# A change to a kernel

A Trainium2 kernel in raw Bass. Each change is traced through the code before it is run; then its result is given, and at the end why.

## The inputs

From the reference program:

~~~python
kernel_name = 'mk_conv_preact_d2_conv_nchw128_r2_3a5c0e'
~~~

The reference program's inputs, by name, type and shape:

~~~text
x: float32 [8, 64, 80, 80]
L0_conv_w_off: float32 [18, 64, 3, 3]
L0_conv_b_off: float32 [18]
L0_conv_w_conv: float32 [64, 64, 3, 3]
L0_conv_b_conv: float32 [64]
L1_conv_gamma: float32 [64]
L1_conv_beta: float32 [64]
L1_conv_w1: float32 [128, 64]
L1_conv_b1: float32 [128]
L1_conv_w2: float32 [64, 128]
L1_conv_b2: float32 [64]
~~~

## The kernel

This version passes the check below. Parts that the changes do not touch are left out, as marked.

~~~python
import itertools
from contextlib import ExitStack
import numpy as np
import concourse.bass as bass
from concourse import mybir
F32 = mybir.dt.float32
BF16 = mybir.dt.bfloat16
F16 = mybir.dt.float16
I32 = mybir.dt.int32
ALU = mybir.AluOpType
ACT = mybir.ActivationFunctionType
AX = mybir.AxisListType
N_IMG, C, H, W = 8, 64, 80, 80
PAIRS = N_IMG // 2
PX = H * W
P = 2 * C
# ... lines 17 to 19 left out
WP = W + 2
HP = H + 2
BAND = 8
BANDS = H // BAND
LAST = PAIRS * BANDS
BPX = BAND * W
TILES = BPX // 128
# ... lines 27 to 32 left out
IMG_ENTRIES = W + PX
X0 = W + 1
# ... lines 35 to 38 left out
AHEAD = 64
# ... lines 40 to 42 left out
PIECE = PX // PIECES
PART = 4
LN_SHIFT = 2.0 ** 30
XBUFS = PAIRS
RING = 3
HALF_NT = NT // 2
ZRING = 3
# ... lines 50 to 57 left out
def constants():
# ... lines 59 to 65 left out
    for j in range(4):
        for dy in range(3):
            for part in (0, C):
                sel[part + PART * (3 * j + dy):part + PART * (3 * j + dy) + 3, dy, j] = 1.0
# ... lines 70 to 89 left out
    put("order", h[:, None] * SPR + np.arange(SPR))
    j = np.arange(GEN)
    put("lower", np.tile((j[None, :] < j[:, None]).reshape(1, -1) * 1.0, (P, 1)))
    return c
class Chain:
    def __init__(self, eng, sem):
        self.eng, self.sem, self.n = eng, sem, 0
    def link(self, ins):
        ins.then_inc(self.sem, 1)
        self.n += 1
        self.eng.wait_ge(self.sem, self.n)
A_LEAD, D_LAG = 12, 14
NORM_IN = A_LEAD + 1
NORM_X1 = BANDS + 2
STAT_SLOTS = (-17, -16, -15, -15)
# ... lines 105 to 112 stand in the diff
    q, rest = divmod(s - offset, BANDS)
    return q if rest == 0 and 0 <= q < PAIRS else None
def program(nc, x_d, w_off_d, b_off_d, w_conv_d, b_conv_d, gamma_d, beta_d, w1_d, b1_d, w2_d, b2_d, const_d, tables, sums, kmap_d, out_d):
    with ExitStack() as ctx:
        def sb(name, shape, dt=F32):
            return ctx.enter_context(nc.sbuf_tensor(name, shape, dt))
        def sem(name):
            return ctx.enter_context(nc.semaphore(name))
        cst = sb("cst", [P, N_CONST])
        def const(name, rows=P):
            a, b = _COLS[name]
            return cst[0:rows, a:b]
        off_lhs = sb("off_lhs", [P, P])
        selz_h = sb("selz_h", [P, 12], F16)
        b_off_raw = sb("b_off_raw", [P, 2 * TAPS])
        conv_lhs = sb("conv_lhs", [P, 2, TAPS, C], F16)
        conv_scale = sb("conv_scale", [P, 4])
        ident_h = sb("ident_h", [P, P], F16)
# ... lines 131 to 138 left out
        xb = [sb(f"xb{k}", [P, X0 + PX + 2 * W]) for k in range(XBUFS)]
# ... lines 140 to 145 left out
        zband = sb("zband", [P, 2, BAND, WP], F16)
        zmoved = sb("zmoved", [P, (ZRING * BAND + 2) * W], F16)
        zeros_h = sb("zeros_h", [P, W], F16)
# ... lines 149 to 152 left out
        wsplit = sb("wsplit", [P, TILES, 2, 2, C], F16)
        wring = sb("wring", [P, 2, RING * BAND + 2, WP], F16)
        xd = sb("xd", [P, 42, 42])
        up = sb("up", [P, BAND, 42])
        hsum = up[:].rearrange("p h w -> p (h w)")[:, 0:BAND * (W // 2)]
        s_band = sb("s_band", [P, BPX], BF16)
        q_band = sb("q_band", [P, BPX], BF16)
        raw = xb[PAIRS - 1]
        at = 0
        w_off_raw = raw[:, at:at + 2 * TAPS * TAPS]
        at += 2 * TAPS * TAPS
        conv_raw = raw[:, at:at + C * TAPS]
        at += C * TAPS
        conv_dup = raw[0:C, at:at + 2 * C * TAPS]
        at += 2 * C * TAPS
# ... lines 168 to 173 stand in the diff
        svs = sb("svs", [P, 2, 28])
        sa = sb("sa", [P, 24])
        b1_gain = sb("b1_gain", [P, 2, 2])
        pos = sb("pos", [P, HALF_NT * 2, 2])
        cell = sb("cell", [P, HALF_NT * 2, 2])
        tent = sb("tent", [P, 2, HALF_NT * 2, 2])
        ent = sb("ent", [P, HALF_NT * 2])
        kmap_px = sb("kmap_px", [H, W, 2])
        kmap = kmap_px[:].rearrange("p w i -> p i w")
        counts_b = sb("counts_b", [P, 2])
        seg = sb("seg", [H, 7, SPR])
        segi = sb("segi", [H, 2, 2, SPR])
        place = sb("place", [H, 2, SPR], F16)
        inside = sb("inside", [P, 4, SLOTS])
        mm = sb("mm", [H, 12])
# ... lines 189 to 195 left out
        hot = prod[0:H].rearrange("p j w -> p (j w)").bitcast(F16)[:, 0:SPR * NSEG].rearrange("p (s n) -> p s n", n=NSEG)
# ... lines 197 to 212 left out
        def windows(dy):
            return bass.AP(patch[:].tensor, patch[:, 0, dy, 0:1].offset,
# ... lines 215 to 217 left out
        def band_of(buf, b):
            return buf[:, X0 + b * BPX:X0 + (b + 1) * BPX]
        def chunk_of(buf, b, k):
            return buf[:, X0 + (2 * b + k) * CPX:X0 + (2 * b + k + 1) * CPX]
        ps = ctx.enter_context(nc.psum_tensor("ps", [P, 8, 512], F32))
        flat = ps[:, :, :].rearrange("p b n -> p (b n)")
        TURN, CONV, TWO, FFN, SMALL = 0, 2, 4, 6, 7
        c_in = sem("c_in"); w_in = sem("w_in")
        setup_dve = sem("setup_dve"); setup_pe = sem("setup_pe"); ready = sem("ready")
        pool_zero = sem("pool_zero"); table_zero = sem("table_zero")
# ... lines 228 to 233 left out
        z_ps = sem("z_ps"); z_high = sem("z_high"); z_sb = sem("z_sb")
        t_ps = sem("t_ps"); tok_ok = sem("tok_ok")
        tok_out = [sem(f"tok_out{k}") for k in range(2)]
        z_shift = [sem(f"z_shift{k}") for k in range(2)]
        off_ps = sem("off_ps"); pos_ok = sem("pos_ok"); idx_ok = sem("idx_ok")
# ... lines 239 to 257 left out
        def _(sp):
            sp.dma_start(cst[:, :], const_d).then_inc(c_in, 16)
            def load_x(q):
                for k in range(PIECES):
                    sp.dma_start(xb[q % XBUFS][:, X0 + k * PIECE:X0 + (k + 1) * PIECE], x_d[q][:, k * PIECE:(k + 1) * PIECE])\
                      .then_inc(x_in[q % XBUFS][k], 16)
            load_x(0)
            for half in range(2):
                sp.dma_start(w_off_raw[half * C:(half + 1) * C, :].rearrange("c (o t) -> c o t", t=TAPS),
                             w_off_d.rearrange("o c a b -> c o (a b)")).then_inc(w_in, 16)
                sp.dma_start(conv_raw[half * C:(half + 1) * C, :],
                             w_conv_d.rearrange("o c a b -> o (c a b)")).then_inc(w_in, 16)
                sp.dma_start(w1_raw[:, half, :], w1_d).then_inc(w_in, 16)
                for k, v in enumerate((b_conv_d, gamma_d, beta_d, None, b2_d)):
                    if v is not None:
                        sp.dma_start(vec[half * C:(half + 1) * C, k:k + 1],
                                     v.rearrange("(c a) -> c a", a=1)).then_inc(w_in, 16)
# ... lines 275 to 281 stand in the diff
                    sp.dma_start(tables[q][a:a + W, 0:C], zero_rows[:, :]).then_inc(table_zero, 16)
                    sp.dma_start(tables[q][a + PX:a + PX + W, C:2 * C], zero_rows[:, :]).then_inc(table_zero, 16)
            def store_tokens(i):
                q, b = divmod(i, BANDS)
                sp.wait_ge(tok_ok, AHEAD + i + 1)
                for im in range(2):
                    for dy in range(2):
                        first = im * IMG_ENTRIES + W - dy * W + b * BPX
                        sp.dma_start(tables[q][first:first + BPX, dy * C:(dy + 1) * C].rearrange("(t p) c -> p t c", p=P),
                                     tok[:, i % 2, :, im, :]).then_inc(tok_out[i % 2], 16)
# ... lines 292 to 297 stand in the diff
                if b % ZRING == ZRING - 1:
                    copies.append((0, BAND - 1, 1))
                sp.wait_ge(z_sb, AHEAD + i + 1)
                sp.wait_ge(off_ps, AHEAD + (i if b == 0 else i - 1))
                for to, first, rows in copies:
                    for dx in range(3):
                        sp.dma_start(zmoved[dx:P - 16:PART, to * W:(to + rows) * W].rearrange("p (h w) -> p h w", w=W),
                                     zband[dx:P - 16:PART, u, first:first + rows, dx:dx + W]).then_inc(z_shift[u], 16)
                if b == 0:
                    sp.dma_start(zmoved[0:P - 16, 0:W], zeros_h[0:P - 16, :]).then_inc(z_shift[u], 16)
                if b == BANDS - 1:
                    sp.dma_start(zmoved[0:P - 16, (at + BAND) * W:(at + BAND + 1) * W], zeros_h[0:P - 16, :]).then_inc(z_shift[u], 16)
            def store_sums(i):
                q, b = divmod(i, BANDS)
                sp.wait_ge(m_sb, AHEAD + 2 * i + 2)
                if b == 0 and q:
                    sp.wait_ge(maps_in, 16 * 4 * q)
                for k in (2, 1, 0):
                    sp.dma_start(sums[k][:, b * BPX:(b + 1) * BPX], m_band[32 * k:32 * k + 2, :]).then_inc(m_out, 16)
            def store_y(i):
                q, b = divmod(i, BANDS)
                u = i % 2
                sp.wait_ge(y_ok, AHEAD + 2 * i + 2)
                sp.dma_start(out_d[q][:, b * BPX:(b + 1) * BPX], e_band[:, u]).then_inc(y_out[u], 16)
            def load_maps(q):
                sp.wait_ge(m_out, AHEAD + 16 * 3 * BANDS * (q + 1))
                for kind in range(3):
                    sp.dma_start(maps[:, kind], sums[kind].rearrange("i (h w) -> h i w", w=W)).then_inc(maps_in, 16)
                sp.dma_start(below[0:H - 1], sums[1][:, W:PX].rearrange("i (h w) -> h i w", w=W)).then_inc(maps_in, 16)
            def store_counts(q):
                sp.wait_ge(kmap_ok, q + 1)
                sp.dma_start(kmap_d.rearrange("(h w) i -> h (w i)", w=W), kmap_px[:].rearrange("p w i -> p (w i)")).then_inc(kmap_out, 16)
            def special(q):
                sp.wait_ge(lst_ok, q + 1)
                runs_here = sp.value_load(runs[0:1, 0:1], min_val=1, max_val=NSEG // SLOTS)
                before = sp.value_load(runs[0:1, 1:2], min_val=0, max_val=NSEG // SLOTS * PAIRS)
                sp.wait_ge(kmap_out, 16 * (q + 1))
                with sp.Fori(0, runs_here) as i:
                    for slot in range(SLOTS):
                        px = sp.value_load(lst[0:1, bass.ds(i * SLOTS + slot, 1)], min_val=0, max_val=PX - SEG)
                        if slot == 0:
                            sp.wait_ge(r_done, AHEAD + before + i)
                        sp.dma_start(counts_b[slot * SEG:(slot + 1) * SEG, :], kmap_d[bass.ds(px, SEG), :]).then_inc(counts_in, 16)
            for s in range(FIRST_SLOT, END_SLOT):
                a, m = inside_all(s + A_LEAD), inside_all(s - D_LAG)
                if s == -10:
                    load_x(1)
                if s == 0:
# ... lines 346 to 364 stand in the diff
        @block.gpsimd
        def _(pool):
            for counter in (d_ok, z_ps, t_ps, wtok_ok, z_sb, z_high, tok_ok, w_sb, w_ps, x1_ok, m_ps, m_sb, feat_ok, h_sb, f_ps, y_ok, e_ok,
                            r_done, conv_ps, off_ps, *tok_out, m_out, *z_shift, *y_out):
                pool.sem_inc(counter, AHEAD)
            nc.gpsimd.memset(zero_rows[:, :], 0.0).then_inc(pool_zero, 1)
# ... lines 371 to 381 stand in the diff
            for n in range(LAST):
                q, b, u = n // BANDS, n % BANDS, n % 2
                if b == 0:
                    for k in range(2):
                        pool.wait_ge(tok_out[k], AHEAD + 16 * 4 * pair_rows(q, k))
                if b % 5 == 0:
                    pool.wait_ge(idx_ok, 2 * q + b // 5 + 1)
                pool.wait_ge(wtok_ok, AHEAD + n - 1)
                for t in range(TILES):
                    for im in range(2):
                        pool.indirect_dma_start(gat[:, u, t, im, :], None, tables[q][:, :],
                                                bass.IndirectOffsetOnAxis(ap=idx_i[:, b * TILES + t, im:im + 1], axis=0))\
                            .then_inc(gat_in[u], 16)
        @block.scalar
        def _(act):
# ... lines 397 to 403 stand in the diff
                nc.scalar.activation(dst, mid, ACT.Exp, scale=-0.5).then_inc(taken, 1)
            def normalised(i):
                q, b = divmod(i, BANDS)
                act.wait_ge(norm_a, q + 1)
                act.wait_ge(z_ps, AHEAD + i)
                act.wait_ge(t_ps, AHEAD + i)
                nc.scalar.activation(g_band[:, :], band_of(xb[q], b), ACT.Identity,
                                     bias=sa[:, 8:9], scale=sa[:, 7:8]).then_inc(g_ok, 1)
            def tokens(i):
                act.wait_ge(t_ps, AHEAD + i + 1)
                act.wait_ge(tok_out[i % 2], AHEAD + 16 * 4 * (i // 2))
                nc.scalar.activation(tok[:, i % 2].rearrange("p t i c -> p (t i c)"), flat[:, TURN * 512:TURN * 512 + BPX],
                                     ACT.Copy).then_inc(tok_ok, 1)
            def partial_sums(i):
                act.wait_ge(z_ps, AHEAD + i + 1)
                act.wait_ge(z_shift[i % 2], AHEAD + 16 * shifts_before(i, i % 2))
                act.wait_ge(z_sb, AHEAD + i)
                nc.scalar.activation(zband[:, i % 2, :, 1:1 + W], ps[:, TWO:TWO + 2, 0:CPX].rearrange("p k (r w) -> p k r w", w=W),
                                     ACT.Copy).then_inc(z_high, 1)
            def high_part(n):
                u = n % 2
                act.wait_ge(corners_ok, n + 1)
                act.wait_ge(w_ps, AHEAD + n)
                nc.scalar.activation(wsplit[:, :, :, 0, :].rearrange("p t i c -> p (t i) c"),
                                     gat[:, u].rearrange("p t i (k c) -> p (t i) k c", k=2)[:, :, 0, 0:C],
# ... lines 429 to 434 stand in the diff
                image = flat[:, TURN * 512:TURN * 512 + BPX].bitcast(F16).rearrange("p (i h w) -> p i h w", i=2, w=W)
                if n % RING == 0 and b > 0:
                    nc.scalar.activation(wring[:, :, 0, 1:1 + W], wring[:, :, RING * BAND, 1:1 + W], ACT.Copy)
                    nc.scalar.activation(wring[:, :, RING * BAND + 1, 1:1 + W], image[:, :, 0, :], ACT.Copy)
                nc.scalar.activation(wring[:, :, at:at + BAND, 1:1 + W], image, ACT.Copy).then_inc(w_sb, 1)
            def features(i):
                q, b = divmod(i, BANDS)
                u, sv = i % 2, svs[:, q % 2]
                src = band_of(xb[q], b)
                act.wait_ge(norm_b, q + 1)
                act.wait_ge(x1_ok, AHEAD + i + 1)
                act.wait_ge(m_ps, AHEAD + 2 * i)
                nc.scalar.activation(s_band[:, :], src, ACT.Sign, bias=sv[:, 8:9], scale=sv[:, 7:8])
                nc.scalar.activation(q_band[:, :], src, ACT.Square, bias=sv[:, 8:9], scale=sv[:, 7:8])
                act.wait_ge(d_ok, AHEAD + i + 1)
# ... lines 450 to 456 left out
                q = i // BANDS
                act.wait_ge(bias_ok, q + 1)
                act.wait_ge(h_ps, 2 * i + k + 1)
                act.wait_ge(f_ps, AHEAD + 2 * i + k - 1)
                for im in range(2):
                    ins = nc.scalar.activation(hid[:, k, im, :], ps[:, TWO + im, 0:CPX], ACT.Relu, bias=b1_gain[:, q % 2, im:im + 1])
                ins.then_inc(h_sb, 1)
            def own_term(i):
                q, b = divmod(i, BANDS)
                u, sv = i % 2, svs[:, q % 2]
                act.wait_ge(norm_b, q + 1)
                act.wait_ge(x1_ok, AHEAD + i + 1)
                act.wait_ge(y_out[u], AHEAD + 16 * (i // 2))
                nc.scalar.activation(e_band[:, u, :], band_of(xb[q], b), ACT.Identity,
                                     bias=sv[:, 24:25], scale=sv[:, 23:24]).then_inc(e_ok, 1)
# ... lines 472 to 478 stand in the diff
                before = act.value_load(runs[0:1, 1:2], min_val=0, max_val=NSEG // SLOTS * PAIRS)
                with act.Fori(0, runs_here) as i:
                    batch = before + i
                    px = []
                    for slot in range(SLOTS):
                        px.append(act.value_load(lst[0:1, bass.ds(i * SLOTS + slot, 1)], min_val=0, max_val=PX - SEG))
                        if slot == 0:
                            act.wait_ge(r_done, AHEAD + before + i)
                        act.wait_ge(lst_ok, q + 1)
                        ins = nc.scalar.activation(patch[:, slot], x[:, bass.ds(px[slot] + X0 - W - 1, 3 * W)].rearrange(
                            "p (r w) -> p r w", w=W)[:, :, 0:SEG + 2], ACT.Identity, bias=sv[:, 8:9], scale=sv[:, 7:8])
                    ins.then_inc(r_act, 1)
                    act.wait_ge(r_dve, batch * 6 + 1)
                    for dy in range(3):
                        ins = nc.scalar.activation(split_pixels(gsq[:, 3 * dy:3 * dy + 3]), windows(dy), ACT.Square)
# ... lines 494 to 541 left out
        def _(v):
# ... lines 543 to 550 left out
            def next_stats(q, first, end):
                for n in range(first, end):
                    v.wait_ge(x_in[q][(n * STAT) // PIECE], 16)
                    ins = nc.vector.bn_stats(stats_a[:, n * 6:(n + 1) * 6], xb[q][:, X0 + n * STAT:X0 + (n + 1) * STAT])
# ... lines 555 to 576 left out
            def setup_offsets():
# ... lines 578 to 580 left out
                for im in range(2):
                    a = slice(im * C, (im + 1) * C)
                    for part in range(2):
                        columns = off_lhs[a, part * C:part * C + 12 * PART].rearrange("p (j a b) -> p j a b", j=4, b=PART)
# ... lines 585 to 595 left out
                link(nc.vector.tensor_copy(selz_h[:, :], const("selz")))
                link(nc.vector.tensor_copy(place[:].rearrange("p a n -> p (a n)"), const("place", H)))
                nc.vector.tensor_tensor(b_both, b_conv, b2, ALU.add).then_inc(ready, 1)
            def late_setup():
                link(nc.vector.tensor_copy(ident_h[:, :], const("ident")))
                link(nc.vector.tensor_reduce(conv_scale[:, 0:1], conv_raw[:, :], AX.X, ALU.max))
                link(nc.vector.tensor_reduce(conv_scale[:, 1:2], conv_raw[:, :], AX.X, ALU.min))
                link(nc.vector.scalar_tensor_tensor(out=conv_scale[:, 0:1], in0=conv_scale[:, 1:2], scalar=-1.0, in1=conv_scale[:, 0:1],
                                                    op0=ALU.mult, op1=ALU.max))
                link(nc.vector.tensor_scalar(conv_scale[:, 2:3], conv_scale[:, 0:1], 1e-30, 1.0 / 256, ALU.max, ALU.mult))
                link(nc.vector.reciprocal(conv_scale[:, 3:4], conv_scale[:, 2:3]))
                dup = conv_dup[:, :].rearrange("p (t a c) -> p t a c", t=TAPS, a=2)
                for a in range(2):
                    ins = nc.vector.tensor_scalar(dup[:, :, a, :], conv_raw[0:C, :].rearrange("p (c t) -> p t c", t=TAPS),
                                                  conv_scale[0:C, 3:4], None, ALU.mult)
                ins.then_inc(ready, 1)
                v.wait_ge(setup_pe, 3)
                turned = flat[:, 0:TAPS * C]
                link(nc.vector.tensor_copy(conv_lhs[:, 0].rearrange("p t c -> p (t c)"), turned))
# ... lines 615 to 620 stand in the diff
                low = zband[C:P, i % 2, :, 1:1 + W].rearrange("p (k r) w -> p k r w", k=2)
                nc.vector.tensor_tensor(low, ps[C:P, TWO:TWO + 2, 0:CPX].rearrange("p k (r w) -> p k r w", w=W), low,
                                        ALU.subtract).then_inc(z_sb, 1)
            def positions(i):
                b = i % BANDS
                t0 = b % (BANDS // 2) * TILES
                v.wait_ge(off_ps, AHEAD + i + 1)
                offs = ps[:, FFN, 0:4 * TILES].rearrange("p (t i o) -> p t i o", i=2, o=2)
                for im in range(2):
                    ins = nc.vector.scalar_tensor_tensor(
                        out=pos[:, 2 * t0:2 * (t0 + TILES), :].rearrange("p (t i) o -> p t i o", i=2)[:, :, im], in0=offs[:, :, im],
                        scalar=1.0 / TAPS, in1=grid_b[:, b * TILES:(b + 1) * TILES, :], op0=ALU.mult, op1=ALU.add)
                ins.then_inc(pos_ok, 1)
                v.wait_ge(pos_ok, i + 1)
            def indices(q, half):
# ... lines 636 to 650 left out
                for dx in range(2):
                    for dy in range(2):
                        ins = nc.vector.tensor_tensor(wgt[:, 2 * t0:2 * (t0 + HALF_NT), 2 * dx + dy], tent[:, dx, :, 0], tent[:, dy, :, 1],
                                                      ALU.mult)
                        if dx + dy < 2:
# ... lines 656 to 658 left out
            def weighted(n, half):
# ... lines 660 to 663 left out
                at = b * 2 * TILES + TILES * half
                wb = wgt[:, at:at + TILES, :].rearrange("p t k -> p (t k)").unsqueeze(2).broadcast_to([P, 4 * TILES, C])
# ... lines 666 to 678 left out
            def residual(n):
# ... lines 680 to 683 left out
                xs = band_of(xb[q % XBUFS], b).rearrange("p (k n) -> p k n", k=2)
                nc.vector.scalar_tensor_tensor(out=xs, in0=ps[:, CONV:CONV + 2, 0:CPX], scalar=conv_scale[:, 2:3], in1=xs,
                                               op0=ALU.mult, op1=ALU.add).then_inc(x1_ok, 1)
            def measure(n):
                q, b = n // BANDS, n % BANDS
                x = xb[q % XBUFS]
# ... lines 690 to 694 left out
            def downsample(i):
                q, b = divmod(i, BANDS)
                img = band_of(xb[q], b).rearrange("p (n b) -> p n b", b=2)
                link(nc.vector.tensor_tensor(hsum, img[:, :, 0], img[:, :, 1], ALU.add))
                hs = hsum.rearrange("p (h a w) -> p h a w", a=2, w=W // 2)
                rows = xd[:, b * (BAND // 2) + 1:(b + 1) * (BAND // 2) + 1, :]
# ... lines 701 to 730 left out
            def norm_bias(q):
                v.wait_ge(gain_ps, q + 1)
                nc.vector.tensor_scalar(b1_gain[:, q % 2, :], ps[:, FFN:FFN + 2, 0], b1, None, ALU.add).then_inc(bias_ok, 1)
            def difference(i):
# ... lines 735 to 737 left out
                half = b * (BAND // 2)
                for a in range(2):
                    link(nc.vector.scalar_tensor_tensor(
                        out=upr[:, :, a, :], in0=xd[:, half + 1:half + 1 + BAND // 2, :], scalar=3.0,
                        in1=xd[:, half + 2 * a:half + 2 * a + BAND // 2, :], op0=ALU.mult, op1=ALU.add))
# ... lines 743 to 747 left out
                nc.vector.scalar_tensor_tensor(out=d_band[:, u, :], in0=d_band[:, u, :], scalar=-1.0 / 64,
                                               in1=band_of(xb[q], b), op0=ALU.mult, op1=ALU.add).then_inc(d_ok, 1)
            def output(i, k):
# ... lines 751 to 754 left out
                nc.vector.tensor_tensor(y, ps[:, FFN, 0:CPX], y, ALU.add).then_inc(y_ok, 1)
# ... lines 756 to 834 left out
            def special(q):
                x, sv = xb[q], svs[:, q % 2]
                runs_here = v.value_load(runs[0:1, 0:1], min_val=1, max_val=NSEG // SLOTS)
                before = v.value_load(runs[0:1, 1:2], min_val=0, max_val=NSEG // SLOTS * PAIRS)
                with v.Fori(0, runs_here) as i:
# ... lines 840 to 846 left out
                    starts = [v.value_load(lst[0:1, bass.ds(i * SLOTS + slot, 1)], min_val=0, max_val=PX - SEG) for slot in range(SLOTS)]
# ... lines 848 to 851 left out
                    nc.vector.tensor_scalar(inside[:, 1], px0, float(PX - W), None, ALU.is_lt)
                    nc.vector.tensor_scalar(inside[:, 2], col0, 0.0, None, ALU.is_gt)
                    rlink(nc.vector.tensor_scalar(inside[:, 3], col0, float(W - SEG), None, ALU.is_lt))
                    for n, dy in enumerate((0, 2)):
                        edge = patch[:, :, dy, :]
                        ins = nc.vector.tensor_tensor(edge, edge, inside[:, n].unsqueeze(2).broadcast_to([P, SLOTS, SEG + 2]), ALU.mult)
                    rlink(ins)
                    for n, dx in ((2, 0), (3, SEG + 1)):
                        edge = patch[:, :, :, dx]
# ... lines 861 to 864 left out
                    for dy in range(3):
                        ins = nc.vector.tensor_tensor(split_pixels(prod[:, 3 * dy:3 * dy + 3, :]), windows(dy),
# ... lines 867 to 871 left out
                    dots = ps[:, FFN, 0:2 * GEN]
                    rlink(nc.vector.tensor_copy(rn[:, 5].rearrange("p j i -> p (j i)"), dots))
                    nc.vector.tensor_scalar(rn[:, 0].rearrange("p j i -> p (j i)"), ps[:, FFN, 2 * GEN:4 * GEN], 1e-24, None,
# ... lines 875 to 908 left out
                    for dy, bank in enumerate((0, 1, TWO)):
                        ins = nc.vector.tensor_tensor(split_pixels(prod[:, 3 * dy:3 * dy + 3, :]),
                                                      split_pixels(ps[:, bank, 0:3 * P].rearrange("p (j w) -> p j w", w=P)), windows(dy),
                                                      ALU.mult)
                        if dy == 2:
# ... lines 914 to 916 left out
                    v.wait_ge(r_dve, batch * 6 + 6)
                    for slot in range(SLOTS):
                        part = slice(slot * SEG, (slot + 1) * SEG)
                        v.wait_ge(lst_ok, q + 1)
                        ins = nc.vector.scalar_tensor_tensor(out=agg1[:, part], in0=x[:, bass.ds(starts[slot] + X0, SEG)], scalar=b_both,
                                                             in1=agg0[:, part], op0=ALU.add, op1=ALU.add)
                    rlink(ins)
                    assert k_own[0] == LINKS, k_own
                    v.wait_ge(r_pe, batch * 4 + 4)
                    nc.vector.tensor_tensor(y_sp[:, :], ps[:, TWO, 0:P], agg1[:, :], ALU.add).then_inc(r_done, 1)
                    v.wait_ge(y_fix, (batch + 1) * (16 * SLOTS))
                nc.vector.memset(done_mark[:, 0:1], 0.0).then_inc(pair_done, 1)
            next_stats(0, 0, 16)
            setup_offsets()
            for s in range(FIRST_SLOT, END_SLOT):
# ... lines 932 to 937 stand in the diff
                    ranked(at_slot(s, MAPS + 4))
                if n is not None:
                    link(weighted(n, 0))
                    link(weighted(n, 1))
                if i1 is not None:
                    positions(i1)
                if n is not None:
                    link(add_columns(n))
                    add_rows(n)
                if r is not None:
                    residual(r)
                if norm is not None:
                    variance(svs[:, norm % 2], SMALL, grp_out, ln_in, norm + 1)
                if norm_in is not None:
                    variance(sa, SMALL, grp_out_a, ln_in_a, norm_in + 1)
# ... lines 953 to 964 left out
                        downsample(m1)
                    if m1 % BANDS < BANDS - 1:
                        downsample(m1 + 1)
                    difference(m1)
                if norm is not None:
                    norm_scale(norm)
                if norm_in is not None:
                    input_norm_end(norm_in)
                if a is not None:
                    low_sums(a)
                if m is not None:
                    output(m, 1)
                if r is not None:
                    measure(r)
                    if r % BANDS == BANDS - 1:
# ... lines 980 to 987 stand in the diff
                    marks(at_slot(s, MAPS + 2))
                for k, offset in enumerate(STAT_SLOTS):
                    if at_slot(s, offset) is not None and at_slot(s, offset) > 0:
                        next_stats(at_slot(s, offset), 4 * k, 4 * k + 4)
                if at_slot(s, -NORM_IN - 1) is not None:
                    input_norm_begin(at_slot(s, -NORM_IN - 1))
                if i1 is not None and i1 % 5 == 4:
                    indices(i1 // BANDS, i1 % BANDS // 5)
                if at_slot(s, MAPS + 4) is not None:
                    listed(at_slot(s, MAPS + 4))
                    special(at_slot(s, MAPS + 4))
        @block.tensor
        def _(pe):
            pe.wait_ge(c_in, 16)
            ident = const("ident")
            pe.wait_ge(ready, 1)
            read = {TURN: None, TWO: None, FFN: None, SMALL: None}
# ... lines 1005 to 1007 left out
            def late_setup():
                pe.wait_ge(ready, 2)
                take(TURN)
                for t in range(TAPS):
                    ins = nc.tensor.transpose(ps[:, t // 8, (t % 8) * C:(t % 8 + 1) * C], conv_dup[:, t * P:(t + 1) * P],
                                              const("ident", C)[:, 0:C])
                ins.then_inc(setup_pe, 1)
                nc.tensor.transpose(ps[:, 3, 0:P], w1_raw[:, :, :].rearrange("p a c -> p (a c)"), ident).then_inc(setup_pe, 1)
                nc.tensor.transpose(ps[:, 2, 0:C], w2_raw[:, :], const("ident", C)[:, 0:C]).then_inc(setup_pe, 1)
                pe.wait_ge(ready, 3)
# ... lines 1018 to 1022 left out
            def gain_bias(q):
                sv = svs[:, q % 2]
                pe.wait_ge(norm_b, q + 1)
                take(FFN)
                take(SMALL)
                for im in range(2):
                    a = slice(im * C, (im + 1) * C)
                    ins = nc.tensor.matmul(ps[:, FFN + im, 0:1], w1_dup[a, :], sv[a, 16:17], start=True, stop=True)
                ins.then_inc(gain_ps, 1)
                read[FFN] = read[SMALL] = (bias_ok, q + 1)
            def partial_sums(i):
                pe.wait_ge(g_ok, i + 1)
                take(TWO)
                for k in range(2):
                    ins = nc.tensor.matmul(ps[:, TWO + k, 0:CPX], off_lhs[:, :], g_band[:, k * CPX:(k + 1) * CPX],
                                           start=True, stop=True)
                ins.then_inc(z_ps, 1)
                read[TWO] = (z_sb, AHEAD + i + 1)
            def tokens(i):
                pe.wait_ge(g_ok, i + 1)
                take(TURN)
                for t in range(TILES):
                    ins = nc.tensor.transpose(ps[:, TURN + t // 4, (t % 4) * P:(t % 4 + 1) * P], g_band[:, t * P:(t + 1) * P], ident)
                ins.then_inc(t_ps, 1)
                read[TURN] = (tok_ok, AHEAD + i + 1)
            def offsets(i):
                b = i % BANDS
# ... lines 1050 to 1059 stand in the diff
            def turn_back(n):
                pe.wait_ge(wtok_ok, AHEAD + n + 1)
                take(TURN)
                for im in range(2):
                    for t in range(TILES):
                        k = im * TILES + t
                        ins = nc.tensor.transpose(flat[:, TURN * 512 + k * C:TURN * 512 + (k + 1) * C].bitcast(F16),
                                                  wsplit[:, t, im].rearrange("p a c -> p (a c)"), ident_h[:, :])
                ins.then_inc(w_ps, 1)
                read[TURN] = (w_sb, AHEAD + n + 1)
            def convolve(n, k):
                b = n % BANDS
                first = 1 + BAND * (n % RING) + k * ROWS
                if k == 1 and b < BANDS - 1:
                    pe.wait_ge(w_sb, AHEAD + n + 2)
# ... lines 1075 to 1079 left out
                for a in range(2):
                    for t in order:
                        dy, dx = t // 3, t % 3
                        lo = 1 if b == 0 and k == 0 and dy == 0 else 0
                        hi = ROWS - 1 if b == BANDS - 1 and k == 1 and dy == 2 else ROWS
                        for im in range(2):
                            ins = nc.tensor.matmul(ps[im * C:(im + 1) * C, CONV + k, lo * W:hi * W], conv_lhs[:, a, t, :],
                                                   wring[:, im, first - 1 + dy + lo:first - 1 + dy + hi, dx:dx + W],
                                                   start=(a == 0 and t == order[0]), stop=(a == 1 and t == order[-1]))
                ins.then_inc(conv_ps, 1)
            def hidden(i, k):
# ... lines 1091 to 1094 left out
                for im in range(2):
                    a = slice(im * C, (im + 1) * C)
                    ins = nc.tensor.matmul(ps[:, TWO + im, 0:CPX], w1_gain[a, q % 2, :], chunk_of(xb[q], b, k)[a, :], start=True, stop=True)
                ins.then_inc(h_ps, 1)
                read[TWO] = (h_sb, AHEAD + 2 * i + k + 1)
            def second(i, k):
                pe.wait_ge(h_sb, AHEAD + 2 * i + k + 1)
                take(FFN)
                for im in range(2):
                    ins = nc.tensor.matmul(ps[im * C:(im + 1) * C, FFN, 0:CPX], w2_lhs[:, :], hid[:, k, im, :], start=True, stop=True)
                ins.then_inc(f_ps, 1)
                read[FFN] = (y_ok, AHEAD + 2 * i + k + 1)
# ... lines 1107 to 1141 left out
            def special(q):
                take(TURN)
                take(FFN)
                pe.wait_ge(lst_ok, q + 1)
                runs_here = pe.value_load(runs[0:1, 0:1], min_val=1, max_val=NSEG // SLOTS)
                before = pe.value_load(runs[0:1, 1:2], min_val=0, max_val=NSEG // SLOTS * PAIRS)
                with pe.Fori(0, runs_here) as i:
# ... lines 1149 to 1152 left out
                    for j in range(GEN):
                        nc.tensor.matmul(ps[:, FFN, 2 * j:2 * j + 2], prod[:, j, :], const("blk")[:, 0:2], start=True, stop=True)
                    for j in range(GEN):
                        ins = nc.tensor.matmul(ps[:, FFN, 2 * GEN + 2 * j:2 * GEN + 2 * j + 2], gsq[:, j, :],
# ... lines 1157 to 1162 left out
                                               wrep[:, j].rearrange("p i c -> p (i c)"), ident, start=True, stop=True)
                    ins.then_inc(r_pe, 1)
                    pe.wait_ge(r_dve, batch * 6 + 6)
                    pe.wait_ge(lst_ok, q + 1)
                    for im in range(2):
                        a = slice(im * C, (im + 1) * C)
                        ins = nc.tensor.matmul(ps[:, im, 0:P], w1_dup[a, :], agg0[a, :], start=True, stop=True)
                    ins.then_inc(r_pe, 1)
                    pe.wait_ge(r_act, batch * 5 + 5)
                    pe.wait_ge(lst_ok, q + 1)
                    for im in range(2):
                        ins = nc.tensor.matmul(ps[im * C:(im + 1) * C, TWO, 0:P], w2_lhs[:, :], hid_sp[:, im, :], start=True, stop=True)
                    ins.then_inc(r_pe, 1)
                    pe.wait_ge(r_done, AHEAD + batch + 1)
            for s in range(FIRST_SLOT, END_SLOT):
# ... lines 1178 to 1183 stand in the diff
                    pixel_sums(m, 0)
                if c1 is not None:
                    convolve(c1, 1)
                if norm is not None:
                    group_mean(svs[:, norm % 2], grp_in, grp_out, norm + 1, ln_in, 2 * norm + 1)
                if norm_in is not None:
                    group_mean(sa, grp_in_a, grp_out_a, norm_in + 1, ln_in_a, norm_in + 1)
                if at_slot(s, NORM_X1 + 1) is not None:
                    gain_bias(at_slot(s, NORM_X1 + 1))
                if at_slot(s, MAPS + 1) is not None:
                    small_step(at_slot(s, MAPS + 1), 1)
                if at_slot(s, MAPS + 3) is not None:
                    small_step(at_slot(s, MAPS + 3), 3)
                if m is not None:
                    hidden(m, 1)
                    second(m, 0)
                if a is not None:
                    tokens(a)
                if m is not None:
                    pixel_sums(m, 1)
                if a is not None:
                    partial_sums(a)
                if n is not None:
                    turn_back(n)
                if m is not None:
                    second(m, 1)
                if c0 is not None:
                    convolve(c0, 0)
                if i is not None and at_slot(s, MAPS + 4) is None:
                    offsets(i)
                if at_slot(s, MAPS + 1) is not None:
# ... lines 1215 to 1222 stand in the diff
                    if i is not None:
                        offsets(i)
_INS = ["x", "L0_conv_w_off", "L0_conv_b_off", "L0_conv_w_conv", "L0_conv_b_conv", "L1_conv_gamma", "L1_conv_beta",
        "L1_conv_w1", "L1_conv_b1", "L1_conv_w2", "L1_conv_b2"]
def kernel(**inputs):
    import concourse.bacc as bacc
    from concourse.bass_utils import run_bass_kernel_spmd as run
    nc = bacc.Bacc("TRN2", target_bir_lowering=False, num_devices=1)
    arrays, args = {}, []
    for name in _INS:
        a = np.ascontiguousarray(inputs[name])
        if name == "x":
            a = a.reshape(PAIRS, P, PX)
        arrays[name] = a
        args.append(nc.dram_tensor(name, a.shape, F32, kind="ExternalInput").ap())
    arrays["consts"] = constants()
    args.append(nc.dram_tensor("consts", (P, N_CONST), F32, kind="ExternalInput").ap())
    args.append([nc.dram_tensor(f"table{q}", (2 * IMG_ENTRIES, ENTRY), F32).ap() for q in range(PAIRS)])
    args.append(nc.dram_tensor("sums", (3, 2, PX), F32).ap())
    args.append(nc.dram_tensor("kmap_d", (PX, 2), F32).ap())
    out = nc.dram_tensor("y", (PAIRS, P, PX), F32, kind="ExternalOutput").ap()
# ... lines 1244 to 1246 left out
~~~

## The check

Each version is built for the chip and then run in the instruction-level simulator with its race detector on. The run must end, and the outputs must be finite and agree with the reference within bounds. A version can fail by a data race, a semaphore race, a deadlock, NaN or inf, wrong values, a read of memory that it has not written, or a refusal by the build. The simulator fills memory that was never written with NaN and refuses most reads of bytes that still belong to an earlier tile.

## Change 1, to the kernel above

~~~diff
--- before.py
+++ after.py
@@ -105,8 +105,9 @@
 MAPS = D_LAG + BANDS
 FIRST_SLOT, END_SLOT = -NORM_IN - 1, BANDS * (PAIRS - 1) + MAPS + 5
 SHIFTS = [3 + 3 * (b % ZRING == 0 and b > 0) + 3 * (b % ZRING == ZRING - 1) + (b == 0) + (b == BANDS - 1) for b in range(BANDS)]
+ZFULL = 3000
 def shifts_before(i, u):
-    return sum(SHIFTS[k % BANDS] for k in range(i) if k % 2 == u)
+    return sum(SHIFTS[k % BANDS] if k >= BANDS else 3 for k in range(i) if k % 2 == u)
 def inside_all(i):
     return i if 0 <= i < LAST else None
 def at_slot(s, offset):
@@ -168,6 +169,7 @@
         w1_raw = raw[:, at:at + 2 * C].rearrange("p (a c) -> p a c", a=2)
         at += 2 * C
         w2_raw = raw[0:C, at:at + HID]
+        zfull = raw[:, ZFULL:ZFULL + HP * W // 2].bitcast(F16)
         stats = sb("stats", [P, CHUNKS * 6])
         stats_a = sb("stats_a", [P, 16 * 6])
         b_mean = sb("b_mean", [P, 2])
@@ -275,7 +277,7 @@
             sp.dma_start(vec[:, 3:4], b1_d.rearrange("(c a) -> c a", a=1)).then_inc(w_in, 16)
             sp.dma_start(w2_raw[:, :], w2_d).then_inc(w_in, 16)
             sp.dma_start(b_off_raw[:, :], b_off_d.rearrange("(a n) -> a n", a=1).broadcast_to([P, 2 * TAPS])).then_inc(w_in, 16)
-            sp.wait_ge(pool_zero, 4)
+            sp.wait_ge(pool_zero, 5)
             for q in range(PAIRS):
                 for im in range(2):
                     a = im * IMG_ENTRIES
@@ -292,6 +294,12 @@
             def shift_taps(i):
                 b, u = i % BANDS, i % 2
                 at = 1 + BAND * (b % ZRING)
+                if i < BANDS:
+                    sp.wait_ge(z_sb, AHEAD + i + 1)
+                    for dx in range(3):
+                        sp.dma_start(zfull[dx:P - 16:PART, (1 + b * BAND) * W:(1 + (b + 1) * BAND) * W].rearrange("p (h w) -> p h w", w=W),
+                                     zband[dx:P - 16:PART, u, :, dx:dx + W]).then_inc(z_shift[u], 16)
+                    return
                 copies = [(at, 0, BAND)]
                 if b % ZRING == 0 and b > 0:
                     copies.append((1 + BAND * ZRING, 0, 1))
@@ -346,19 +354,20 @@
                     load_x(2)
                 if s == BANDS // 2:
                     sp.wait_ge(ready, 3)
+                    sp.wait_ge(off_ps, AHEAD + BANDS)
                     load_x(3)
                 if at_slot(s, MAPS) is not None:
                     load_maps(at_slot(s, MAPS))
                 if at_slot(s, MAPS + 3) is not None:
                     store_counts(at_slot(s, MAPS + 3))
-                if a is not None and a % BANDS == 1:
+                if a is not None and a % BANDS == 1 and a > BANDS:
                     shift_taps(a - 1)
                 if a is not None:
                     store_tokens(a)
                 if m is not None:
                     store_sums(m)
                     store_y(m)
-                if a is not None and a % BANDS > 0:
+                if a is not None and (a % BANDS > 0 or a == 0):
                     shift_taps(a)
                 if at_slot(s, MAPS + 4) is not None:
                     special(at_slot(s, MAPS + 4))
@@ -371,11 +380,10 @@
             nc.gpsimd.memset(zeros_h[:, :], 0.0).then_inc(pool_zero, 1)
             nc.gpsimd.memset(zband[:], 0.0).then_inc(pool_zero, 1)
             nc.gpsimd.memset(zmoved[:, :], 0.0).then_inc(pool_zero, 1)
+            nc.gpsimd.memset(zfull, 0.0).then_inc(pool_zero, 1)
             nc.gpsimd.memset(wring[:], 0.0).then_inc(pool_zero, 1)
             nc.gpsimd.memset(patch[:], 0.0).then_inc(pool_zero, 1)
-            for k in range(PAIRS):
-                if k == PAIRS - 1:
-                    pool.wait_ge(ready, 3)
+            for k in range(PAIRS - 1):
                 nc.gpsimd.memset(xb[k][:, 0:X0], 0.0).then_inc(pool_zero, 1)
                 nc.gpsimd.memset(xb[k][:, X0 + PX:], 0.0).then_inc(pool_zero, 1)
             pool.wait_ge(table_zero, 16 * 4 * PAIRS)
@@ -397,7 +405,7 @@
             own = Chain(act, act_own)
             act.preload_act_table_set("natural_log_exp_and_others")
             act.wait_ge(c_in, 16)
-            act.wait_ge(pool_zero, 5)
+            act.wait_ge(pool_zero, 3)
             def rsqrt_seed(src, mid, dst, given, taken, count):
                 act.wait_ge(given, count)
                 own.link(nc.scalar.activation(mid, src, ACT.Ln))
@@ -429,6 +437,8 @@
                                      ACT.Copy).then_inc(high_ok, 1)
             def to_ring(n):
                 b, at = n % BANDS, 1 + BAND * (n % RING)
+                if n == 0:
+                    act.wait_ge(pool_zero, 6)
                 act.wait_ge(w_ps, AHEAD + n + 1)
                 act.wait_ge(conv_ps, AHEAD + 2 * (n - 2))
                 act.wait_ge(w_sb, AHEAD + n)
@@ -472,7 +482,8 @@
             def special(q):
                 x, sv = xb[q], svs[:, q % 2]
                 act.wait_ge(lst_ok, q + 1)
-                act.wait_ge(pool_zero, 6 + 2 * PAIRS)
+                act.wait_ge(pool_zero, 7 + 2 * (PAIRS - 1))
+                act.wait_ge(ready, 3)
                 for u in range(2):
                     act.wait_ge(y_out[u], AHEAD + 16 * pair_rows(q, u))
                 runs_here = act.value_load(runs[0:1, 0:1], min_val=1, max_val=NSEG // SLOTS)
@@ -615,6 +626,8 @@
                 link(nc.vector.tensor_tensor(conv_lhs[:, 1].rearrange("p t c -> p (t c)"), turned,
                                              conv_lhs[:, 0].rearrange("p t c -> p (t c)"), ALU.subtract))
                 link(nc.vector.tensor_copy(w1_dup[:, :], ps[:, 3, 0:P]))
+                nc.vector.memset(xb[PAIRS - 1][:, 0:X0], 0.0)
+                nc.vector.memset(xb[PAIRS - 1][:, X0 + PX:], 0.0)
                 nc.vector.tensor_copy(w2_lhs[:, :], ps[:, 2, 0:C]).then_inc(ready, 1)
             def low_sums(i):
                 v.wait_ge(z_high, AHEAD + i + 1)
@@ -932,6 +945,8 @@
                 n, a, m, r = inside_all(s), inside_all(s + A_LEAD), inside_all(s - D_LAG), inside_all(s - 2)
                 m1, i1 = inside_all(s + 1 - D_LAG), inside_all(s + A_LEAD - 3)
                 norm, norm_in = at_slot(s, NORM_X1), at_slot(s, -NORM_IN)
+                if s == 0:
+                    late_setup()
                 if at_slot(s, MAPS + 2) is not None:
                     counts(at_slot(s, MAPS + 2))
                 if at_slot(s, MAPS + 4) is not None:
@@ -980,8 +995,6 @@
                         norm_begin(r // BANDS)
                 if norm is not None:
                     norm_gain(norm)
-                if s == -8:
-                    late_setup()
                 if at_slot(s, MAPS) is not None:
                     extremes(at_slot(s, MAPS))
                 if at_slot(s, MAPS + 2) is not None:
@@ -1050,10 +1063,11 @@
                 for u in range(2):
                     pe.wait_ge(z_shift[u], AHEAD + 16 * shifts_before(i + 1 if b == BANDS - 1 else i + 2, u))
                 take(FFN)
+                moved, top = (zfull, b * BAND) if i < BANDS else (zmoved, b % ZRING * BAND)
                 for n in range(TILES):
                     for dy in range(3):
-                        at = (b % ZRING * BAND + dy) * W + n * P
-                        ins = nc.tensor.matmul(ps[:, FFN, 4 * n:4 * n + 4], zmoved[:, at:at + P], selz_h[:, 4 * dy:4 * dy + 4],
+                        at = (top + dy) * W + n * P
+                        ins = nc.tensor.matmul(ps[:, FFN, 4 * n:4 * n + 4], moved[:, at:at + P], selz_h[:, 4 * dy:4 * dy + 4],
                                                start=(dy == 0), stop=(dy == 2))
                 ins.then_inc(off_ps, 1)
                 read[FFN] = (pos_ok, i + 1)
@@ -1178,6 +1192,8 @@
                 n, c1, c0 = inside_all(s), inside_all(s - 2), inside_all(s - 1)
                 a, m, i = inside_all(s + A_LEAD), inside_all(s - D_LAG), inside_all(s + A_LEAD - 2)
                 norm, norm_in = at_slot(s, NORM_X1), at_slot(s, -NORM_IN)
+                if s == 0:
+                    late_setup()
                 if m is not None:
                     hidden(m, 0)
                 if m is not None:
@@ -1215,8 +1231,6 @@
                     small_step(at_slot(s, MAPS + 1), 2)
                 if at_slot(s, MAPS + 3) is not None:
                     small_step(at_slot(s, MAPS + 3), 4)
-                if s == -8:
-                    late_setup()
                 if at_slot(s, MAPS + 4) is not None:
                     small_step(at_slot(s, MAPS + 4), 5)
                     special(at_slot(s, MAPS + 4))
~~~

### Trace

1. Hunks in order.
- `ZFULL = 3000`; `shifts_before` counts 3 per band for k < 10.
- `zfull`, an fp16 view of `raw` (`xb[3]`).
- SP's start waits `pool_zero` 5, was 4.
- `shift_taps(i)` for i < 10 writes `zfull` and returns.
- `load_x(3)` gains a wait on `off_ps`; the `shift_taps` call conditions change.
- Pool adds a memset of `zfull`, drops the margin memsets of `xb[3]` and the wait on `ready` 3.
- Activation starts at `pool_zero` 3; `to_ring(0)` waits 6; `special` waits 13 and `ready` 3.
- Vector `late_setup` clears the `xb[3]` margins. Both `late_setup` calls move from the end of slot -8 to the start of slot 0.
- `offsets` picks `zfull` or `zmoved`.

2. Bytes of `zfull`. HP*W//2 = 82*80/2 = 3280 fp32 columns, so 3000..6280, viewed as 6560 fp16 = 82 rows of 80. `raw` holds 162 + 576 + 1152 + 128 = 2018 columns, then `w2_raw`. Its transpose fills the rows of `ps[:, 2, 0:C]`, so HID is at most 128, ending at 2146. The margins are 0..81 and 6481..6641. Nothing printed overlaps 3000..6280 except x of pair 3. No SBUF is added.

3. `pool_zero` order: zero_rows 1, zeros_h 2, zband 3, zmoved 4, zfull 5, wring 6, patch 7, then 2 for each of three buffers, 13. SP needs the rows, zeros, zmoved and zfull: 5 covers them. Activation's first pooled target is `zband`: 3 covers it. `wring` is first written in `to_ring(0)`: 6 covers it. `special` waits 7 + 2*3 = 13, which is reached. Any `pool_zero` wait in left-out lines cannot be judged.

4. Shift schedule. Slot -12: a = 0, `(a % BANDS > 0 or a == 0)` runs `shift_taps(0)`. a = 1: the first condition fails because a > 10 is false, the second runs `shift_taps(1)`. Up to a = 9 it is one each. a = 10: none. a = 11: `shift_taps(10)`, then `shift_taps(11)`. The same holds at 21 and 31. Each band is shifted exactly once.

5. Counts. Bands 0..9 issue 3 DMAs each and `shifts_before` adds 3 each: u = 0 after ten bands is 15, u = 1 is 15. Band 10 (b = 0) issues 3 + 1 = `SHIFTS[0]`. Band 12 (b = 2) issues 6, as in the list; band 13 (b = 3) issues 6; band 19 (b = 9) has b%3 = 0, so 3 + 3 + 1 = 7, matching. Could a later DMA's partial increments satisfy a wait for an earlier one? Band i+2 is issued after `z_sb` i+3, and Activation's `partial_sums(i+2)` first waits the full count for band i, so no two bands overlap on one semaphore.

6. Contents. Band b lands in rows 1+8b..8+8b. `offsets` reads rows 8b+dy onward, ten rows in all, so image rows 8b-1..8b+8. b = 0 reads row 0, b = 9 reads row 81, both zero from the memset. Band 4 reads row 41, band 5's first row; the wait uses `shifts_before(i + 2, u)`, which covers band 5. Partitions with index 3 modulo 4, and 112..127, are never written by a DMA, and the memset made them zero. The memset reaches the tensor engine through `pool_zero` 5, SP, `z_shift`. The stationary operand is [128,128] fp16 against fp16 `selz_h`, legal as before.

7. Dropping `off_ps` for i < 10: is there an overwrite? Bands occupy disjoint rows, so there is nothing to guard. From i = 10, `zmoved` is rebuilt: row 0 from `zeros_h`, rows 1..8 from band 10; band 11's rows 9..16. The next wrap, row 0 from band 12, waits `off_ps` 11, past band 10. No pair-0 leftover is read.

8. `load_x(3)` overwrites `zfull` and the weights. At slot 5 SP waits `off_ps` >= AHEAD+10, so `offsets(0..9)` have finished. Those waited for every `z_shift` DMA, which orders the writes too. `ready` 3 follows `setup_pe` 3 and the vector reads of `conv_raw`. Both orders close.

9. Margins. The memset of `xb[3][:, 0:X0]` hits `w_off_raw` (0..162), which `setup_offsets` reads earlier on the same engine with links around it. Its `ready` 3 increment is on the vector copy to `w2_lhs` that follows both margin memsets. The engine is strict FIFO; the last instruction of such a run carries the increment, which covers the earlier ones. Activation's `special` waits for it. `load_x(3)` begins at X0, disjoint from them.

10. Who needs `late_setup` before slot 0? `ident_h` is used in `turn_back(0)`, slot 0 after the new call. `conv_lhs` is used at slot 1, `conv_scale` at slot 2, `w1_dup` at 12. `tokens` uses the fp32 `ident`, `offsets` uses `selz_h` from `setup_offsets`. Nothing printed reads early.

11. PSUM in the new place. `take(TURN)` waits `tok_ok` for band 11. Transposes fill banks 0, 1, 3 and 2; the first `convolve` is at slot 1, so CONV is idle. The tensor engine then waits `ready` 3 before `tokens(12)`. Vector at slot 0 starts with `late_setup`, which touches no other bank. Activation may be working on banks 4 and 5, which differ.

12. Deadlock? Vector waits `setup_pe` 3; the tensor engine must finish slot -1. There `offsets(9)` needs bands up to 9 shifted (SP slot -3) and `pos_ok` 9, from `positions(8)` in vector slot -1. `tokens(11)` on Activation needs `t_ps` 12 and `tok_out[1]` for bands up to 9. SP at slot -1 waits `off_ps` for `offsets(9)`, which needs nothing later from SP. At slot -12 SP waits `z_sb` 1, before `load_x(1)`; `low_sums(0)` needs only x of pair 0. No cycle appears. Activation's slot order is left out.

13. Pool lost `ready` 3. Its gathers wait `tok_out`, `idx_ok` and `wtok_ok`, and write only `gat`; nothing there belongs to `late_setup`.

14. Weighing. No fault was met. The riskiest access is x of pair 3 landing over `zfull`, closed by `sp.wait_ge(off_ps, AHEAD + BANDS)`. Remaining doubt lies in unseen aliases or waits. The forecast is a pass.

Verdict before the run: it passes the check (chance of passing: 86 in 100).

### Result

The version passed the check.

## Why change 1 passed

A near version read memory that it had not written, or went out of bounds:

~~~text
RuntimeError: Attempt to read data for sbuf tensor ident_h (id: 12) accessed memory that's uninitialized
~~~

From that version to this one:

~~~diff
--- before.py
+++ after.py
@@ -946,4 +946,6 @@
                 m1, i1 = inside_all(s + 1 - D_LAG), inside_all(s + A_LEAD - 3)
                 norm, norm_in = at_slot(s, NORM_X1), at_slot(s, -NORM_IN)
+                if s == 0:
+                    late_setup()
                 if at_slot(s, MAPS + 2) is not None:
                     counts(at_slot(s, MAPS + 2))
@@ -994,6 +996,4 @@
                 if norm is not None:
                     norm_gain(norm)
-                if s == 0:
-                    late_setup()
                 if at_slot(s, MAPS) is not None:
                     extremes(at_slot(s, MAPS))
@@ -1193,4 +1193,6 @@
                 a, m, i = inside_all(s + A_LEAD), inside_all(s - D_LAG), inside_all(s + A_LEAD - 2)
                 norm, norm_in = at_slot(s, NORM_X1), at_slot(s, -NORM_IN)
+                if s == 0:
+                    late_setup()
                 if m is not None:
                     hidden(m, 0)
@@ -1230,6 +1232,4 @@
                 if at_slot(s, MAPS + 3) is not None:
                     small_step(at_slot(s, MAPS + 3), 4)
-                if s == 0:
-                    late_setup()
                 if at_slot(s, MAPS + 4) is not None:
                     small_step(at_slot(s, MAPS + 4), 5)
~~~

The easiest place to break is the moved `late_setup`. It is the printed writer of `ident_h`: `link(nc.vector.tensor_copy(ident_h[:, :], const("ident")))`. The first reader is `turn_back(0)`, whose transposes take `ident_h[:, :]` in the tensor engine's slot 0.

Here both calls open slot 0. The tensor engine's `late_setup` executes `pe.wait_ge(ready, 2)` and `pe.wait_ge(ready, 3)` before it can reach `turn_back(0)`. Vector raises `ready` to 2 and 3 only after the linked copy of `ident_h`.

In the near version both calls stood at the end of slot 0, after `turn_back(n)` and after `add_rows(n)`. `turn_back(0)` waits only on `wtok_ok` and on `take(TURN)`; neither depends on the `ident_h` copy. The message names `ident_h` as uninitialized; the reader is likely that transpose. In the kernel before the change, `if s == -8:` put the setup eight slots ahead.

The rule, that a buffer's writer must be ordered before its first reader, comes from the code and the message. The simulator pass settles nothing about the chip.

The trace in hindsight. The forecast was right. Step 10 decided it: it places the first use of `ident_h` in `turn_back(0)`, "slot 0 after the new call", which is the order that the near version lacked. The counts of steps 3, 4, 5 and 12 hold on recount: 13 Pool increments, each band shifted once, 15 transfers per parity over the first ten bands, `pos_ok` 9 from `positions(8)`. Step 14 called `load_x(3)` over `zfull` the riskiest; its closure holds too. Steps 3 and 12 left waits and Activation's slot order to unprinted lines, and the pass settles those for the simulator. Step 9 leans on the increment of the later vector copy for two memsets without their own increments; the chip side is not run.

To carry over. When a one-time setup call is moved later in a slotted schedule, list every buffer it writes and find each one's first reader, including readers earlier in the same slot on the other engine. Then check that the reader's engine passes a wait that the setup's write feeds.
